# A change to a kernel

A Trainium2 kernel in raw Bass. Each change is traced through the code before it is run; then its result is given, and at the end why.

## The inputs

The reference program's inputs, by name, type and shape:

~~~text
x: float32 [32, 32, 512]
ctx_1024: float32 [32, 257, 512]
mask_Bx1xSxS2_bf1: bool [32, 1, 32, 257]
L0_xattn_Wq: float32 [512, 512]
L0_xattn_bq: float32 [512]
L0_xattn_Wk: float32 [512, 512]
L0_xattn_bk: float32 [512]
L0_xattn_Wv: float32 [512, 512]
L0_xattn_bv: float32 [512]
L0_xattn_Wo: float32 [512, 512]
L0_xattn_bo: float32 [512]
L0_xattn_rel_emb: float32 [2047, 16]
L0_attn_q_weight: float32 [512, 16, 32]
L0_attn_v_weight: float32 [512, 16, 32]
L0_attn_out_w: float32 [512, 512]
L0_attn_out_b: float32 [512]
L0_ffn_w_gate: int32 [1536, 512]
L0_ffn_w_up: int32 [1536, 512]
L0_ffn_w_down: int32 [512, 1536]
~~~

## The kernel

This version passes the check below. Parts that the changes do not touch are left out, as marked.

~~~python
import math
from contextlib import ExitStack
import concourse.bass as bass
from concourse import mybir
ALU = mybir.AluOpType
ACT = mybir.ActivationFunctionType
AX = mybir.AxisListType
F32 = mybir.dt.float32
F32R = mybir.dt.float32r
I32 = mybir.dt.int32
U8 = mybir.dt.uint8
P = 128
BANK = 512
Q32 = 32
HI, LO = 0, 1
PASSES = ((HI, HI), (HI, LO), (LO, HI))
def perceiver_kernel(
    nc, x, ctx_in, mask, wq, bq, wk, bk, wv, bv, wo, bo, rel_emb, q_weight, v_weight, out_w, out_b,
    w_gate, w_up, w_down, out,
):
    NB, T, D = x.shape
    S = ctx_in.shape[1]
    HD = q_weight.shape[2]
    H = q_weight.shape[1]
    HID = w_gate.shape[0]
    DC = D // P
    G = H * HD // P
    HG = P // HD
    TOK = NB * T
    NT = TOK // P
    SF = 2 * P
    SP_ = S + 1
    SC = 3 * P
    NPAIR = NB // 2
    NJ = HID // P
    MAX_REL = (rel_emb.shape[0] - 1) // 2
    RL = T + S - 1
    SCALE = float(HD) ** -0.5
    INV = 1.0 / math.sqrt(HD)
    WSCALE = 1.0 / 127.0
    EPS = 1e-5
    assert (T, HD, D, S, NB) == (Q32, Q32, BANK, SF + 1, Q32) and RL <= 288
    RLP = 288
    rel_dram = nc.dram_tensor("rel_scratch", (H, RLP), F32, kind="Internal").ap()
    vtail_dram = nc.dram_tensor("vtail_scratch", (NB, D), F32, kind="Internal").ap()
    with ExitStack() as keep:
        def sb(name, shape, dt=F32, stack=keep):
            return stack.enter_context(nc.sbuf_tensor(name, shape, dt))
        def sem(name):
            return keep.enter_context(nc.semaphore(name))
        bank = [keep.enter_context(nc.psum_tensor(f"bank{i}", [P, BANK], F32)) for i in range(8)]
# ... lines 52 to 57 left out
        mv = sb("mv", [P, NT, 2])
        ve = sb("ve", [P, NT])
# ... lines 60 to 74 left out
        V = sb("V", [P, 2, 4, D], F32, ph1)
# ... lines 76 to 82 left out
        PT = sb("PT", [P, 2, 3, BANK], F32, ph1)
# ... lines 84 to 102 left out
        vw = sb("vw", [P, DC, D], F32, ph2)
# ... lines 104 to 107 left out
        qw = sb("qw", [P, DC, D], F32, ph2)
# ... lines 109 to 112 left out
        q2n = sb("q2n", [P, NT, D], F32, ph2)
        mbd = sb("mbd", [P, G, P], F32, ph2)
# ... lines 115 to 120 left out
        lg2 = sb("lg2", [P, H, Q32], F32, ph2)
        e2 = sb("e2", [P, H, Q32], F32, ph2)
        p2 = sb("p2", [P, H, Q32], F32, ph2)
        p2T = sb("p2T", [P, H, Q32], F32, ph2)
# ... lines 125 to 127 left out
        pbd = sb("pbd", [P, H, 4, Q32], F32, ph2)
# ... lines 129 to 139 left out
        xh3 = sb("xh3", [P, NT, D], F32, ph3)
# ... lines 141 to 161 left out
        v_filled, v_made = sem("v_filled"), sem("v_made")
        s_filled, s_biased = sem("s_filled"), sem("s_biased")
# ... lines 164 to 166 left out
        o_filled, o_moved = sem("o_filled"), sem("o_moved")
        qbd_made, bm_made, ktail_made = sem("qbd_made"), sem("bm_made"), sem("ktail_made")
        ln_step, ln_var, ln_std, xh_made, xh_used = (
            sem(n) for n in ("ln_step", "ln_var", "ln_std", "xh_made", "xh_used"))
# ... lines 171 to 175 left out
        m_filled, m_made = sem("m_filled"), sem("m_made")
# ... lines 177 to 179 left out
        q2_filled, q2_made = sem("q2_filled"), sem("q2_made")
        qn_filled, qn_made = sem("qn_filled"), sem("qn_made")
        dq_made, l_filled, l_read, e2_made, p2T_made, pbd_made = (
            sem(n) for n in ("dq_made", "l_filled", "l_read", "e2_made", "p2T_made", "pbd_made"))
        l2_made = sem("l2_made")
        q2bd_made = sem("q2bd_made")
        z_filled, z_moved = sem("z_filled"), sem("z_moved")
# ... lines 187 to 191 left out
        fw_filled, fw_hi, fw_lo = sem("fw_filled"), sem("fw_hi"), sem("fw_lo")
# ... lines 193 to 195 left out
        out_stored = sem("out_stored")
        zero_made = sem("zero_made")
        N0 = DC + DC + 2
        block = keep.enter_context(nc.Block())
        def wait_alone(eng, s, value):
            eng.wait_ge(s, value)
            eng.sem_inc(passed, 1)
# ... lines 203 to 205 left out
            def w_nat(w):
                return w.rearrange("(c p) n -> p c n", p=P)
# ... lines 208 to 215 left out
            def load_ctx(q, par):
                for b in range(2):
                    sp.dma_start(ctxn[:, par, 2 * b:2 * b + 2, :],
                                 ctx_in[2 * q + b, 0:SF, :].rearrange("(c p) m -> p c m", p=P)
                                 ).then_inc(ctx_in_s[par], 16)
            def load_vtail(q):
                sp.dma_start(vtail[0:1, :, :],
                             vtail_dram[bass.ds(2 * q, 2), :].rearrange("(o b) n -> o b n", o=1)
                             ).then_inc(vtail_in, 16)
            def load_mask(q):
                for b in range(2):
                    for h in range(HG):
                        sp.dma_start(masku[h * T:(h + 1) * T, b, :], mask[2 * q + b, 0, :, :]
                                     ).then_inc(mask_in, 16)
# ... lines 230 to 244 left out
            def next_ctx(q, par):
                wait_alone(sp, split_filled, N0 + 8 * q + 4)
                load_ctx(q + 2, par)
            def step(p, par, ctx_more):
                wait_alone(sp, bm_made, 2 * p + 2)
                load_mask(p + 1)
                wait_alone(sp, o_filled, 2 * p + 2)
                load_vtail(p + 1)
                if ctx_more:
                    next_ctx(p + 2, par)
# ... lines 255 to 269 left out
            def load_w(j, par):
                sp.dma_start(w_int[:, par, 0, :], w_gate[bass.ds(j * P, P), :]).then_inc(wi_in[par], 16)
                sp.dma_start(w_int[:, par, 1, :], w_up[bass.ds(j * P, P), :]).then_inc(wi_in[par], 16)
                sp.dma_start(w_int[:, par, 2, :].rearrange("p (c k) -> p c k", c=DC),
                             w_down[:, bass.ds(j * P, P)].rearrange("(c p) k -> p c k", p=P)
                             ).then_inc(wi_in[par], 16)
# ... lines 276 to 295 left out
            def link(ins):
                step_n[0] += 1
                ins.then_inc(pool_step, 1)
                pool.wait_ge(pool_step, step_n[0])
# ... lines 300 to 393 left out
            def convert(n, j2, half, par):
                pool.wait_ge(wi_in[par], 48 * j2 + 48 * (half * NJ // 2 + 1))
                if not (isinstance(n, int) and n < 2):
                    wait_alone(pool, fw_filled, 3 * n - 3)
                pool.tensor_copy(w_f[:, par], w_int[:, par]).then_inc(wf_made, 1)
# ... lines 399 to 405 left out
        def _(pe):
            def mm3(dst, lhs, rhs, first, last):
                for n, (a, b) in enumerate(PASSES):
                    ins = pe.matmul(dst, lhs(a), rhs(b), start=first and n == 0, stop=last and n == 2)
                return ins
# ... lines 411 to 468 left out
            def turn(q, par, m):
                pe.wait_ge(lo_made, N0 + 8 * q + m - 1)
                for i in range(4):
                    ins = pe.transpose(bank[m % 2][:, i * P:(i + 1) * P],
                                       ctxn[:, par, i, m * P:(m + 1) * P], ident[:])
                ins.then_inc(split_filled, 1)
            def keys(q, g):
                pe.wait_ge(lo_made, N0 + 8 * q + 4 + max(g - 1, 0))
                for m in range(DC):
                    ins = mm3(bank[g % 2][:], lambda a: wkT[:, a, m, g * P:(g + 1) * P],
                              lambda b: ctxT[:, b, m, :], m == 0, m == DC - 1)
                ins.then_inc(split_filled, 1)
            def values(q, i, first):
                if not (first and i < 2):
                    pe.wait_ge(v_made, 4 * q + i - 1)
                for m in range(DC):
                    ins = mm3(bank[2 + i % 2][:], lambda a: ctxT[:, a, m, i * P:(i + 1) * P],
                              lambda b: wvT[:, b, m, :], m == 0, m == DC - 1)
                ins.then_inc(v_filled, 1)
            def scores(p, b, g, first):
                n = 2 * g + b
                if n == 0:
                    pe.wait_ge(lo_made, N0 + 8 * p + 8)
                    pe.wait_ge(qbd_made, p + 1)
                if not (first and n < 2):
                    pe.wait_ge(s_biased, 8 * p + n - 1)
                ins = mm3(bank[4 + n % 2][:, 0:SP_], lambda a: qbd[:, a, b, g, :],
                          lambda c: kT[:, c, g, b, :], True, True)
                ins.then_inc(s_filled, 1)
            def probs_turn(p, b, c):
                n = 3 * b + c
                if c == 0:
                    pe.wait_ge(norm_done, 2 * p + b + 1)
                if n >= 2:
                    pe.wait_ge(pt_made, 6 * p + n - 1)
                for g in range(G):
                    ins = pe.transpose(bank[(6, 5)[n % 2]][:, g * P:(g + 1) * P], Pn[:, b, g, c * P:(c + 1) * P],
                                       ident[:])
                ins.then_inc(pt_filled, 1)
            def attend(p, par, b, first):
                pe.wait_ge(pt_made, 6 * p + 3 * b + 3)
                if b == 0:
                    pe.wait_ge(v_made, 4 * p + 4)
                    vt_wait(p, par)
                if not (first and b == 0):
                    pe.wait_ge(o_moved, 2 * p + b)
                for g in range(G):
                    cols = slice(g * P, (g + 1) * P)
                    for c in range(3):
                        lhs = V[:, par, 2 * b + c, cols] if c < 2 else vtail[:, b, cols]
                        ins = pe.matmul(bank[7][:, cols], lhs, PT[:, b, c, cols], start=c == 0, stop=c == 2)
                ins.then_inc(o_filled, 1)
            def vt_wait(p, par):
                pe.wait_ge(vtail_in, 16 * p + 16)
            def ctx_wait(q, par):
                pe.wait_ge(ctx_in_s[par], 16 * q + 32 - 16 * par)
            def project(q, par):
                ctx_wait(q, par)
                for m in range(DC):
                    turn(q, par, m)
                for g in range(G):
                    keys(q, g)
                for i in range(4):
                    values(q, i, True)
            def step(p, par, first=False, more=True):
                q = p + 1
                for g in range(G):
                    scores(p, 0, g, first)
                    scores(p, 1, g, first)
                    keys(q, g)
                for i in range(4):
                    values(q, i, False)
                    probs_turn(p, i // 3, i % 3)
                if more:
                    ctx_wait(p + 2, par)
                    turn(p + 2, par, 0)
                probs_turn(p, 1, 1)
                if more:
                    turn(p + 2, par, 1)
                probs_turn(p, 1, 2)
                if more:
                    turn(p + 2, par, 2)
                attend(p, par, 0, first)
                if more:
                    turn(p + 2, par, 3)
                attend(p, par, 1, first)
            project(0, 0)
            ctx_wait(1, 1)
            for m in range(DC):
# ... lines 558 to 565 left out
            def turn_weight(n):
                nat, k = (wo_nat, ow_nat)[n // DC], n % DC
                if k == 0:
                    pe.wait_ge((w_b_in, ow_in)[n // DC], 16)
                if n >= 2:
                    pe.wait_ge(wt_made, n - 1)
                for c in range(DC):
                    ins = pe.transpose(bank[n % 2][:, c * P:(c + 1) * P], nat[:, c, k * P:(k + 1) * P], ident[:])
                ins.then_inc(wt_filled, 1)
            for g in range(G):
                scores(last, 0, g, False)
                scores(last, 1, g, False)
                turn_weight(g)
            for c in range(3):
                probs_turn(last, 0, c)
                turn_weight(4 + c)
            probs_turn(last, 1, 0)
            turn_weight(7)
            probs_turn(last, 1, 1)
            attend(last, 1, 0, False)
            probs_turn(last, 1, 2)
            pe.wait_ge(w_in2, 32)
            for g in range(G):
                cols = slice(g * P, (g + 1) * P)
                for k in range(DC):
                    ins = pe.matmul(bank[2][:, cols], vw[:, k, cols], qw[:, k, cols], start=k == 0, stop=k == DC - 1)
            ins.then_inc(m_filled, 1)
            attend(last, 1, 1, False)
            pe.wait_ge(m_made, 1)
            for g in range(G):
                pe.wait_ge(wt_made, 2 * DC + max(g - 1, 0))
# ... lines 597 to 607 left out
            def turn_x2(half):
                pe.wait_ge(xh_made, 8 + 4 * half + 4)
                for k in range(DC):
                    n = DC * half + k
                    if n >= 2:
                        pe.wait_ge(x2t_made, n - 1)
                    for c in range(4):
                        ins = pe.transpose(bank[n % 2][:, c * P:(c + 1) * P],
                                           xh[half][:, c, k * P:(k + 1) * P], ident[:])
                    ins.then_inc(x2t_filled, 1)
            def queries2(half):
                pe.wait_ge(x2t_made, 4 * half + 4)
                for g in range(G):
                    n = G * half + g
                    if n >= 2:
                        pe.wait_ge(q2_made, n - 1)
                    for k in range(DC):
                        ins = pe.matmul(bank[5 + n % 2][:], qw[:, k, g * P:(g + 1) * P],
                                        xn2T[:, k, half * BANK:(half + 1) * BANK], start=k == 0, stop=k == DC - 1)
                    ins.then_inc(q2_filled, 1)
            def turn_q2(i):
                pe.wait_ge(q2_made, 4 * (i // 4) + 4)
                if i >= 2:
                    pe.wait_ge(qn_made, i - 1)
                for g in range(G):
                    ins = pe.transpose(bank[(4, 7)[i % 2]][:, g * P:(g + 1) * P],
                                       q2T[:, g, i * P:(i + 1) * P], ident[:])
                ins.then_inc(qn_filled, 1)
            def logits2(i):
                pe.wait_ge(dq_made, i + 1)
                pe.wait_ge(q2bd_made, i + 1)
                if i == 0:
                    pe.wait_ge(x2t_made, 8)
                if i >= 2:
                    pe.wait_ge(l_read, i - 1)
                L = bank[i % 2]
                pe.matmul(L[:], halfneg[:], dq[:, i % 2].rearrange("p h s -> p (h s)"), start=True, stop=False,
                          skip_group_check=True)
                for n in range(4):
                    for g in range(G):
                        ins = pe.matmul(L[n * Q32:(n + 1) * Q32, g * P:(g + 1) * P],
                                        q2T[:, g, i * P + n * Q32:i * P + (n + 1) * Q32],
                                        q2bd[:, i % 2, g, n].rearrange("p h s -> p (h s)"),
                                        start=False, stop=g == G - 1, skip_group_check=True)
                ins.then_inc(l_filled, 1)
            def attend2(i):
                pe.wait_ge(pbd_made, i + 1)
                if i >= 1:
                    pe.wait_ge(z_moved, i)
                for h in range(H):
                    g, r = divmod(h, HG)
                    ins = pe.matmul(bank[2][r * Q32:(r + 1) * Q32, g * P:(g + 1) * P],
                                    q2n[:, i, h * HD:(h + 1) * HD], pbd[:, h].rearrange("p n t -> p (n t)"),
                                    start=True, stop=True, skip_group_check=True)
                ins.then_inc(z_filled, 1)
            def project2(i):
                pe.wait_ge(z_moved, i + 1)
                if i == 0:
                    pe.wait_ge(qn_made, NT)
                if i >= 2:
                    pe.wait_ge(x2_made, i - 1)
                for g in range(G):
                    ins = pe.matmul(bank[3 + i % 2][:], zT[:, g, :], w2[:, g, :], start=g == 0, stop=g == G - 1)
                ins.then_inc(y_filled, 1)
            turn_x2(0)
            queries2(0)
            turn_x2(1)
            for i in range(4):
                turn_q2(i)
            queries2(1)
            logits2(0)
            logits2(1)
            for i in range(4, 8):
                turn_q2(i)
            for i in range(NT):
                attend2(i)
                if i + 2 < NT:
                    logits2(i + 2)
                project2(i)
            def turn_x3(half):
                pe.wait_ge(xh_made, 16 + 4 * half + 4)
                if half == 0:
                    pe.wait_ge(q2_made, 8)
                else:
                    pe.wait_ge(x2_made, NT)
                    pe.wait_ge(x3_lo, 4)
                for k in range(DC):
                    if half == 0 and k >= 2:
                        pe.wait_ge(x3_lo, k - 1)
                    b = bank[4 + k] if half else bank[5 + k % 2]
                    for c in range(4):
                        ins = pe.transpose(b[:, c * P:(c + 1) * P], xh3[:, 4 * half + c, k * P:(k + 1) * P], ident[:])
                    ins.then_inc(x3_filled, 1)
            def weights(n, par, w, first=False):
                if w == 0:
                    pe.wait_ge(wf_made, n + 1)
                k = 3 * n + w
                if not (isinstance(n, int) and k < 2):
                    pe.wait_ge(fw_lo, k - 1)
                for c in range(DC):
                    ins = pe.transpose(bank[(3 * par + w) % 2][:, c * P:(c + 1) * P],
                                       w_f[:, par, w, c * P:(c + 1) * P], ident[:])
                ins.then_inc(fw_filled, 1)
            def gate_up(n, par, half, w, filled, freed):
                if w == 0:
                    pe.wait_ge(fw_lo, 3 * n + 3)
                if not (isinstance(n, int) and n < 1):
                    pe.wait_ge(freed, n)
                for k in range(DC):
                    ins = mm3(bank[2 + w][:], lambda a: wT[:, par, w, a, k * P:(k + 1) * P],
                              lambda b: xn3T[:, b, k, half * BANK:(half + 1) * BANK], k == 0, k == DC - 1)
                ins.then_inc(filled, 1)
            def down(n, par, first, last):
                pe.wait_ge(h_lo, n + 1)
                for t in range(4):
                    ins = mm3(bank[4 + t][:], lambda a: hT[:, par, a, t * P:(t + 1) * P],
                              lambda b: wT[:, par, 2, b, :], first, last)
                ins.then_inc(d_done, 1)
            def ffn_step(n, par, half, prev, first_down=False, more=True):
                if more:
                    weights(n + 1, 1 - par, 0)
                gate_up(n, par, half, 0, g_filled, g_made)
                if more:
                    weights(n + 1, 1 - par, 1)
                gate_up(n, par, half, 1, u_filled, h_made)
                if more:
                    weights(n + 1, 1 - par, 2)
                if prev:
                    down(n - 1, 1 - par, first_down, False)
# ... lines 737 to 759 left out
        def _(act):
# ... lines 761 to 792 left out
            def turn_hi(q, m):
                act.wait_ge(split_filled, N0 + 8 * q + m + 1)
                act.copy(ctxT[:, HI, m, :], bank[m % 2][:]).then_inc(hi_made, 1)
            def keys_hi(q, g):
                act.wait_ge(split_filled, N0 + 8 * q + 4 + g + 1)
                act.activation(kT[:, HI, g, :, 0:SF], bank[g % 2][:].rearrange("p (b s) -> p b s", b=2),
                               ACT.Identity, bias=bkc[:, g:g + 1]).then_inc(hi_made, 1)
            def values_out(q, par, i):
                act.wait_ge(v_filled, 4 * q + i + 1)
                act.copy(V[:, par, i, :], bank[2 + i % 2][:]).then_inc(v_made, 1)
            def exps(p, b):
                act.wait_ge(max_made, 2 * p + b + 1)
                for g in range(G):
                    act.activation(Pn[:, b, g, 0:S], Pn[:, b, g, 0:S], ACT.Exp, bias=nmax[:, b, g:g + 1],
                                   accum_out=ssum[:, b, g:g + 1]).then_inc(exp_done, 1)
            def out_move(p, b):
                act.wait_ge(o_filled, 2 * p + b + 1)
                for h in range(HG):
                    rows = slice(h * Q32, (h + 1) * Q32)
                    src = bank[7][rows, :].rearrange("p (g h t) -> p g h t", g=G, h=HG)[:, :, h, :]
                    ins = act.copy(oT[rows, :, :, bass.ds(2 * p + b, 1)], src.unsqueeze(3))
                ins.then_inc(o_moved, 1)
            for m in range(DC):
                turn_hi(0, m)
# ... lines 817 to 820 left out
            for m in range(DC):
                turn_hi(1, m)
            def step(p, par, more=True):
                for g in range(3):
                    keys_hi(p + 1, g)
                exps(p, 0)
                keys_hi(p + 1, 3)
                exps(p, 1)
                for i in range(4):
                    values_out(p + 1, 1 - par, i)
                if more:
                    for m in range(3):
                        turn_hi(p + 2, m)
                out_move(p, 0)
                if more:
                    turn_hi(p + 2, 3)
                out_move(p, 1)
# ... lines 838 to 845 left out
            def weight_out(n):
                dst, k = (woT, owT, w2)[n // DC], n % DC
                act.wait_ge(wt_filled, n + 1)
                act.copy(dst[:, k, :], bank[n % 2][:]).then_inc(wt_made, 1)
# ... lines 850 to 859 left out
            def sqrt_(half, n):
                act.wait_ge(ln_var, n)
                act.activation(std[:, 4 * half:4 * half + 4], ve[:, 4 * half:4 * half + 4], ACT.Sqrt
                               ).then_inc(ln_std, 1)
            def x2t_out(half):
                for k in range(DC):
                    n = DC * half + k
                    act.wait_ge(x2t_filled, n + 1)
                    act.copy(xn2T[:, k, half * BANK:(half + 1) * BANK], bank[n % 2][:]).then_inc(x2t_made, 1)
            def q2_out(half):
                for g in range(G):
                    n = G * half + g
                    act.wait_ge(q2_filled, n + 1)
                    act.copy(q2T[:, g, half * BANK:(half + 1) * BANK], bank[5 + n % 2][:]).then_inc(q2_made, 1)
            def qn_out(i):
                act.wait_ge(qn_filled, i + 1)
                act.copy(q2n[:, i, :], bank[(4, 7)[i % 2]][:]).then_inc(qn_made, 1)
            def z_out(i):
                act.wait_ge(z_filled, i + 1)
                if i >= 1:
                    act.wait_ge(y_filled, i)
                act.copy(zT[:].rearrange("p g c -> p (g c)"), bank[2][:]).then_inc(z_moved, 1)
            def x3_out(half):
                for k in range(DC):
                    n = DC * half + k
                    act.wait_ge(x3_filled, n + 1)
                    b = bank[4 + k] if half else bank[5 + k % 2]
                    act.copy(xn3T[:, HI, k, half * BANK:(half + 1) * BANK], b[:]).then_inc(x3_hi, 1)
            sqrt_(0, 2)
            sqrt_(1, 3)
            x2t_out(0)
            q2_out(0)
            x2t_out(1)
            for i in range(4):
                qn_out(i)
            q2_out(1)
            for i in range(4, 8):
                qn_out(i)
            act.wait_ge(zero_made, 3)
            for i in range(NT):
                act.wait_ge(l2_made, i + 1)
                act.activation(e2[:], lg2[:], ACT.Exp, scale=2.0 * INV).then_inc(e2_made, 1)
                if i >= 1:
                    z_out(i - 1)
                act.wait_ge(p2T_made, i + 1)
                for n in range(4):
                    rows = slice(n * Q32, (n + 1) * Q32)
                    ins = act.copy(pbd[rows, :, n, :], p2T[rows, :, :])
                ins.then_inc(pbd_made, 1)
                if i == 5:
                    sqrt_(0, 4)
            z_out(NT - 1)
            x3_out(0)
            def w_hi(n, par, w):
                act.wait_ge(fw_filled, 3 * n + w + 1)
                if w == 2 and not (isinstance(n, int) and n < 2):
                    act.wait_ge(d_done, n - 1)
                act.copy(wT[:, par, w, HI, :], bank[(3 * par + w) % 2][:]).then_inc(fw_hi, 1)
            def ffn_step(n, par, more=True, turned=False):
                if more:
                    w_hi(n + 1, 1 - par, 0)
# ... lines 921 to 943 left out
        def _(dve):
            ln_n = [0]
            xh_n = [0]
            def link(ins):
                ln_n[0] += 1
                ins.then_inc(ln_step, 1)
                dve.wait_ge(ln_step, ln_n[0])
            def newton(r):
                link(dve.reciprocal(r0[:, r], std[:, r]))
                link(dve.tensor_tensor(r1[:, r], r0[:, r], r0[:, r], ALU.mult))
                link(dve.tensor_tensor(r2[:, r], r1[:, r], ve[:, r], ALU.mult))
                link(dve.tensor_scalar(r1[:, r], r2[:, r], -0.5, 1.5, ALU.mult, ALU.add))
                link(dve.tensor_tensor(rstd[:, r], r1[:, r], r0[:, r], ALU.mult))
# ... lines 957 to 993 left out
            def turn_lo(q, m):
                dve.wait_ge(hi_made, N0 + 8 * q + m + 1)
                dve.tensor_tensor(ctxT[:, LO, m, :], bank[m % 2][:], ctxT[:, HI, m, :].bitcast(F32), ALU.subtract
                                  ).then_inc(lo_made, 1)
            def keys_lo(q, g):
                dve.wait_ge(hi_made, N0 + 8 * q + 4 + g + 1)
                dve.scalar_tensor_tensor(kT[:, LO, g, :, 0:SF], bank[g % 2][:].rearrange("p (b s) -> p b s", b=2),
                                         bkc[:, g:g + 1], kT[:, HI, g, :, 0:SF].bitcast(F32),
                                         ALU.add, ALU.subtract).then_inc(lo_made, 1)
            def bias_in_(p, b, g):
                n = 2 * g + b
                dve.wait_ge(s_filled, 8 * p + n + 1)
                if g == 0:
                    dve.wait_ge(bm_made, 2 * p + b + 1)
                dve.tensor_tensor(Pn[:, b, g, 0:S], bank[4 + n % 2][:, 0:S], biasmask[:, b, g, :], ALU.add
                                  ).then_inc(s_biased, 1)
            def maxes(p, b):
                dve.wait_ge(s_biased, 8 * p + 7 + b)
                dve.tensor_reduce(nmax[:, b, :], Pn[:, b, :, 0:S], AX.X, ALU.max, negate=True).then_inc(max_made, 1)
            def norm(p, b):
                dve.wait_ge(exp_done, 8 * p + 4 * b + 4)
                dve.reciprocal(rsum[:, b, :], ssum[:, b, :]).then_inc(rs_made, 1)
                dve.wait_ge(rs_made, 2 * p + b + 1)
                for g in range(G):
                    ins = dve.tensor_scalar(Pn[:, b, g, 0:S], Pn[:, b, g, 0:S], rsum[:, b, g:g + 1], None, ALU.mult)
                ins.then_inc(norm_done, 1)
            def probs_out(p, n):
                dve.wait_ge(pt_filled, 6 * p + n + 1)
                dve.tensor_copy(PT[:, n // 3, n % 3, :], bank[(6, 5)[n % 2]][:]).then_inc(pt_made, 1)
            for m in range(DC):
                turn_lo(0, m)
            for g in range(G):
                keys_lo(0, g)
            for m in range(DC):
                turn_lo(1, m)
            def step(p, keys_more=True, turn_more=True):
                for g in range(G):
                    bias_in_(p, 0, g)
                    bias_in_(p, 1, g)
                    if keys_more and g < 3:
                        keys_lo(p + 1, g)
                maxes(p, 0)
                maxes(p, 1)
                if keys_more:
                    keys_lo(p + 1, 3)
                norm(p, 0)
                for n in range(6):
                    if turn_more and n >= 4:
                        turn_lo(p + 2, n - 4)
                    probs_out(p, n)
                    if n == 0:
                        norm(p, 1)
                if turn_more:
                    turn_lo(p + 2, 2)
                    turn_lo(p + 2, 3)
            with dve.Fori(0, NPAIR - 2) as p:
                step(p)
            step(NPAIR - 2, turn_more=False)
            step(NPAIR - 1, keys_more=False, turn_more=False)
            dve.wait_ge(m_filled, 1)
            dve.scalar_tensor_tensor(mbd[:], bank[2][:].rearrange("p (g c) -> p g c", g=G), INV,
                                     blockmask[:].unsqueeze(1).to_broadcast([P, G, P]), ALU.mult, ALU.mult
                                     ).then_inc(m_made, 1)
            dve.wait_ge(o_moved, 2 * NPAIR)
            for g in range(G):
                dve.tensor_scalar(oT2[:, g, :], oT2[:, g, :], bvc[:, g:g + 1], None, ALU.add).then_inc(ob_made, 1)
            def ln_tiles(half, dst, stds):
                lo = 4 * half
                for i in range(lo, lo + 4):
                    ins = dve.bn_aggr(mv[:, i, :], stats[:, i, :])
                link(ins)
                r = slice(lo, lo + 4)
                dve.tensor_scalar(ve[:, r], mv[:, r, 1], EPS, None, ALU.add).then_inc(ln_var, 1)
                dve.wait_ge(ln_std, stds)
                newton(r)
                for i in range(lo, lo + 4):
                    dve.tensor_scalar(dst[:, i - lo, :], xres[:, i, :], mv[:, i, 0:1], rstd[:, i:i + 1],
                                      ALU.subtract, ALU.mult).then_inc(xh_made, 1)
            for i in range(NT):
                dve.wait_ge(r1_filled, i + 1)
                dve.wait_ge(xb_made, i + 1)
                dve.tensor_tensor(xres[:, i, :], bank[2 + i % 2][:], xres[:, i, :], ALU.add).then_inc(x1_made, 1)
                dve.wait_ge(x1_made, i + 1)
                link(dve.bn_stats(stats[:, i, :], xres[:, i, :]))
# ... lines 1078 to 1081 left out
            def link2(ins):
                steps[0] += 1
                ins.then_inc(dve2, 1)
                dve.wait_ge(dve2, steps[0])
            def hs(ap):
                return ap.unsqueeze(2).to_broadcast([P, H, Q32])
            def norms(i):
                dve.wait_ge(qn_made, i + 1)
                link2(dve.tensor_tensor(sq[:], q2n[:, i, :], q2n[:, i, :], ALU.mult))
                link2(dve.tensor_reduce(qsq[:], sq[:].rearrange("p (h d) -> p h d", h=H), AX.X, ALU.add))
                if i >= 2:
                    dve.wait_ge(l_filled, i - 1)
                dve.tensor_tensor(dq[:, i % 2], hs(qsq[:]), eye32[:].unsqueeze(1).to_broadcast([P, H, Q32]),
                                  ALU.mult).then_inc(dq_made, 1)
                link2(dve.tensor_scalar(hqsq[:, i % 2], qsq[:], -0.5, None, ALU.mult))
            def block2_out(i):
                dve.wait_ge(y_filled, i + 1)
                dve.wait_ge(xb_made, NT + i + 1)
                dve.tensor_tensor(xres[:, i, :], bank[3 + i % 2][:], xres[:, i, :], ALU.add).then_inc(x2_made, 1)
                dve.wait_ge(x2_made, i + 1)
                link(dve.bn_stats(stats[:, i, :], xres[:, i, :]))
            norms(0)
            norms(1)
            for i in range(NT):
                dve.wait_ge(l_filled, i + 1)
                dve.tensor_tensor(lg[:], bank[i % 2][:].rearrange("p (h s) -> p h s", h=H), hs(hqsq[:, i % 2]),
                                  ALU.add).then_inc(l_read, 1)
                dve.wait_ge(l_read, i + 1)
                link2(dve.tensor_reduce(m2[:], lg[:], AX.X, ALU.max))
                dve.tensor_tensor(lg2[:], lg[:], hs(m2[:]), ALU.subtract).then_inc(l2_made, 1)
                if i + 2 < NT:
                    norms(i + 2)
                dve.wait_ge(e2_made, i + 1)
                link2(dve.tensor_reduce(s2[:], e2[:], AX.X, ALU.add))
                link2(dve.reciprocal(rs2[:], s2[:]))
                link2(dve.tensor_tensor(p2[:], e2[:], hs(rs2[:]), ALU.mult))
                if i:
                    dve.wait_ge(pbd_made, i)
                dve.transpose(p2T[:].rearrange("p h s -> p (h s)"), p2[:].rearrange("p h s -> p (h s)")
                              ).then_inc(p2T_made, 1)
                if i >= 1:
                    block2_out(i - 1)
                if i == 5:
                    ln_tiles(0, xh3[:, 0:4], 4)
            block2_out(NT - 1)
            def x3_low(half):
                cols = slice(half * BANK, (half + 1) * BANK)
                for k in range(DC):
                    b = bank[4 + k] if half else bank[5 + k % 2]
                    dve.wait_ge(x3_hi, 4 * half + k + 1)
                    dve.tensor_tensor(xn3T[:, LO, k, cols], b[:], xn3T[:, HI, k, cols].bitcast(F32),
                                      ALU.subtract).then_inc(x3_lo, 1)
            x3_low(0)
            def w_lo(n, par, w):
                dve.wait_ge(fw_hi, 3 * n + w + 1)
                dve.tensor_tensor(wT[:, par, w, LO, :], bank[(3 * par + w) % 2][:], wT[:, par, w, HI, :].bitcast(F32),
                                  ALU.subtract).then_inc(fw_lo, 1)
# ... lines 1139 to 1171 left out
_INS = ["x", "ctx_1024", "mask_Bx1xSxS2_bf1", "L0_xattn_Wq", "L0_xattn_bq", "L0_xattn_Wk", "L0_xattn_bk",
        "L0_xattn_Wv", "L0_xattn_bv", "L0_xattn_Wo", "L0_xattn_bo", "L0_xattn_rel_emb", "L0_attn_q_weight",
        "L0_attn_v_weight", "L0_attn_out_w", "L0_attn_out_b", "L0_ffn_w_gate", "L0_ffn_w_up", "L0_ffn_w_down"]
_OUTS = [((32, 32, 512), "float32")]
def kernel(**inputs):
# ... lines 1177 to 1181 left out
    for name in _INS:
# ... lines 1183 to 1186 left out
        args.append(nc.dram_tensor(f"in_{name}", a.shape, mybir.dt.from_np(a.dtype), kind="ExternalInput").ap())
    for i, (shape, dtype) in enumerate(_OUTS):
        args.append(nc.dram_tensor(f"out_{i}", shape, mybir.dt.from_np(_np.dtype(dtype)), kind="ExternalOutput").ap())
# ... lines 1190 to 1193 left out
~~~

## The check

Each version is built for the chip and then run in the instruction-level simulator with its race detector on. The run must end, and the outputs must be finite and agree with the reference within bounds. A version can fail by a data race, a semaphore race, a deadlock, NaN or inf, wrong values, a read of memory that it has not written, or a refusal by the build. The simulator fills memory that was never written with NaN and refuses most reads of bytes that still belong to an earlier tile. The race detector takes semaphore waits and drains, with what follows from them, as order. Queue order serves between TensorE's matmuls and transposes, except in the row-tile case below; on another engine it does not order a compute instruction's write after an earlier compute instruction's read, whatever the distance. It also counts as data races, when nothing orders them, two engines on one PSUM bank and 32-partition quadrant, reads included; two matmuls from different row tiles of one tiling mode into one bank and quadrant; and two Pool instructions in which different Q7 cores both read or both write the same 16 partitions, the cores being counted from each operand's start partition. A wait on an engine's compute instruction covers its earlier compute instructions. Most reads of SBUF or PSUM bytes last written under another tensor's name are refused, padding included.

## Change 1, to the kernel above

~~~diff
--- before.py
+++ after.py
@@ -196,6 +196,10 @@
         out_stored = sem("out_stored")
         zero_made = sem("zero_made")
         N0 = DC + DC + 2
+        QN_BANK = (4, 7, 4, 7, 6, 7, 6, 7)
+        O_BANK = (7, 2)
+        KEYS_AFTER = (1, 3, 6, 7)
+        ORDER = ((0, 0), (1, 0), (0, 1), (1, 1), (0, 2), (0, 3), (1, 2), (1, 3))
         block = keep.enter_context(nc.Block())
         def wait_alone(eng, s, value):
             eng.wait_ge(s, value)
@@ -485,8 +489,8 @@
                     ins = mm3(bank[2 + i % 2][:], lambda a: ctxT[:, a, m, i * P:(i + 1) * P],
                               lambda b: wvT[:, b, m, :], m == 0, m == DC - 1)
                 ins.then_inc(v_filled, 1)
-            def scores(p, b, g, first):
-                n = 2 * g + b
+            def scores(p, n, first):
+                b, g = ORDER[n]
                 if n == 0:
                     pe.wait_ge(lo_made, N0 + 8 * p + 8)
                     pe.wait_ge(qbd_made, p + 1)
@@ -505,18 +509,20 @@
                     ins = pe.transpose(bank[(6, 5)[n % 2]][:, g * P:(g + 1) * P], Pn[:, b, g, c * P:(c + 1) * P],
                                        ident[:])
                 ins.then_inc(pt_filled, 1)
-            def attend(p, par, b, first):
+            def attend(p, par, b, first=False, more=True):
                 pe.wait_ge(pt_made, 6 * p + 3 * b + 3)
                 if b == 0:
                     pe.wait_ge(v_made, 4 * p + 4)
                     vt_wait(p, par)
-                if not (first and b == 0):
-                    pe.wait_ge(o_moved, 2 * p + b)
+                else:
+                    pe.wait_ge(v_made, 4 * p + (8 if more else 4))
+                if b == 0 and not first:
+                    pe.wait_ge(o_moved, 2 * p)
                 for g in range(G):
                     cols = slice(g * P, (g + 1) * P)
                     for c in range(3):
                         lhs = V[:, par, 2 * b + c, cols] if c < 2 else vtail[:, b, cols]
-                        ins = pe.matmul(bank[7][:, cols], lhs, PT[:, b, c, cols], start=c == 0, stop=c == 2)
+                        ins = pe.matmul(bank[O_BANK[b]][:, cols], lhs, PT[:, b, c, cols], start=c == 0, stop=c == 2)
                 ins.then_inc(o_filled, 1)
             def vt_wait(p, par):
                 pe.wait_ge(vtail_in, 16 * p + 16)
@@ -532,10 +538,12 @@
                     values(q, i, True)
             def step(p, par, first=False, more=True):
                 q = p + 1
-                for g in range(G):
-                    scores(p, 0, g, first)
-                    scores(p, 1, g, first)
-                    keys(q, g)
+                for n in range(8):
+                    scores(p, n, first)
+                    if n in KEYS_AFTER:
+                        keys(q, KEYS_AFTER.index(n))
+                if not first:
+                    pe.wait_ge(o_moved, 2 * p)
                 for i in range(4):
                     values(q, i, False)
                     probs_turn(p, i // 3, i % 3)
@@ -551,7 +559,7 @@
                 attend(p, par, 0, first)
                 if more:
                     turn(p + 2, par, 3)
-                attend(p, par, 1, first)
+                attend(p, par, 1)
             project(0, 0)
             ctx_wait(1, 1)
             for m in range(DC):
@@ -573,8 +581,8 @@
                     ins = pe.transpose(bank[n % 2][:, c * P:(c + 1) * P], nat[:, c, k * P:(k + 1) * P], ident[:])
                 ins.then_inc(wt_filled, 1)
             for g in range(G):
-                scores(last, 0, g, False)
-                scores(last, 1, g, False)
+                scores(last, 2 * g, False)
+                scores(last, 2 * g + 1, False)
                 turn_weight(g)
             for c in range(3):
                 probs_turn(last, 0, c)
@@ -582,15 +590,15 @@
             probs_turn(last, 1, 0)
             turn_weight(7)
             probs_turn(last, 1, 1)
-            attend(last, 1, 0, False)
+            attend(last, 1, 0)
             probs_turn(last, 1, 2)
             pe.wait_ge(w_in2, 32)
             for g in range(G):
                 cols = slice(g * P, (g + 1) * P)
                 for k in range(DC):
-                    ins = pe.matmul(bank[2][:, cols], vw[:, k, cols], qw[:, k, cols], start=k == 0, stop=k == DC - 1)
+                    ins = pe.matmul(bank[3][:, cols], vw[:, k, cols], qw[:, k, cols], start=k == 0, stop=k == DC - 1)
             ins.then_inc(m_filled, 1)
-            attend(last, 1, 1, False)
+            attend(last, 1, 1, more=False)
             pe.wait_ge(m_made, 1)
             for g in range(G):
                 pe.wait_ge(wt_made, 2 * DC + max(g - 1, 0))
@@ -630,7 +638,7 @@
                 if i >= 2:
                     pe.wait_ge(qn_made, i - 1)
                 for g in range(G):
-                    ins = pe.transpose(bank[(4, 7)[i % 2]][:, g * P:(g + 1) * P],
+                    ins = pe.transpose(bank[QN_BANK[i]][:, g * P:(g + 1) * P],
                                        q2T[:, g, i * P:(i + 1) * P], ident[:])
                 ins.then_inc(qn_filled, 1)
             def logits2(i):
@@ -663,7 +671,7 @@
             def project2(i):
                 pe.wait_ge(z_moved, i + 1)
                 if i == 0:
-                    pe.wait_ge(qn_made, NT)
+                    pe.wait_ge(qn_made, 4)
                 if i >= 2:
                     pe.wait_ge(x2_made, i - 1)
                 for g in range(G):
@@ -674,20 +682,20 @@
             turn_x2(1)
             for i in range(4):
                 turn_q2(i)
-            queries2(1)
             logits2(0)
             logits2(1)
-            for i in range(4, 8):
-                turn_q2(i)
+            queries2(1)
             for i in range(NT):
                 attend2(i)
+                if i < 4:
+                    turn_q2(4 + i)
                 if i + 2 < NT:
                     logits2(i + 2)
                 project2(i)
             def turn_x3(half):
                 pe.wait_ge(xh_made, 16 + 4 * half + 4)
                 if half == 0:
-                    pe.wait_ge(q2_made, 8)
+                    pe.wait_ge(qn_made, NT)
                 else:
                     pe.wait_ge(x2_made, NT)
                     pe.wait_ge(x3_lo, 4)
@@ -709,8 +717,7 @@
                                        w_f[:, par, w, c * P:(c + 1) * P], ident[:])
                 ins.then_inc(fw_filled, 1)
             def gate_up(n, par, half, w, filled, freed):
-                if w == 0:
-                    pe.wait_ge(fw_lo, 3 * n + 3)
+                pe.wait_ge(fw_lo, 3 * n + w + 1)
                 if not (isinstance(n, int) and n < 1):
                     pe.wait_ge(freed, n)
                 for k in range(DC):
@@ -719,6 +726,7 @@
                 ins.then_inc(filled, 1)
             def down(n, par, first, last):
                 pe.wait_ge(h_lo, n + 1)
+                pe.wait_ge(fw_lo, 3 * n + 3)
                 for t in range(4):
                     ins = mm3(bank[4 + t][:], lambda a: hT[:, par, a, t * P:(t + 1) * P],
                               lambda b: wT[:, par, 2, b, :], first, last)
@@ -809,7 +817,7 @@
                 act.wait_ge(o_filled, 2 * p + b + 1)
                 for h in range(HG):
                     rows = slice(h * Q32, (h + 1) * Q32)
-                    src = bank[7][rows, :].rearrange("p (g h t) -> p g h t", g=G, h=HG)[:, :, h, :]
+                    src = bank[O_BANK[b]][rows, :].rearrange("p (g h t) -> p g h t", g=G, h=HG)[:, :, h, :]
                     ins = act.copy(oT[rows, :, :, bass.ds(2 * p + b, 1)], src.unsqueeze(3))
                 ins.then_inc(o_moved, 1)
             for m in range(DC):
@@ -821,9 +829,10 @@
             for m in range(DC):
                 turn_hi(1, m)
             def step(p, par, more=True):
-                for g in range(3):
-                    keys_hi(p + 1, g)
+                keys_hi(p + 1, 0)
+                keys_hi(p + 1, 1)
                 exps(p, 0)
+                keys_hi(p + 1, 2)
                 keys_hi(p + 1, 3)
                 exps(p, 1)
                 for i in range(4):
@@ -866,19 +875,30 @@
                     n = DC * half + k
                     act.wait_ge(x2t_filled, n + 1)
                     act.copy(xn2T[:, k, half * BANK:(half + 1) * BANK], bank[n % 2][:]).then_inc(x2t_made, 1)
-            def q2_out(half):
-                for g in range(G):
+            def q2_out(half, groups):
+                for g in groups:
                     n = G * half + g
                     act.wait_ge(q2_filled, n + 1)
                     act.copy(q2T[:, g, half * BANK:(half + 1) * BANK], bank[5 + n % 2][:]).then_inc(q2_made, 1)
             def qn_out(i):
                 act.wait_ge(qn_filled, i + 1)
-                act.copy(q2n[:, i, :], bank[(4, 7)[i % 2]][:]).then_inc(qn_made, 1)
+                act.copy(q2n[:, i, :], bank[QN_BANK[i]][:]).then_inc(qn_made, 1)
             def z_out(i):
                 act.wait_ge(z_filled, i + 1)
                 if i >= 1:
                     act.wait_ge(y_filled, i)
                 act.copy(zT[:].rearrange("p g c -> p (g c)"), bank[2][:]).then_inc(z_moved, 1)
+            def exps2(i):
+                act.wait_ge(l2_made, i + 1)
+                act.activation(e2[:], lg2[:], ACT.Exp, scale=2.0 * INV).then_inc(e2_made, 1)
+            def pbd_out(i):
+                act.wait_ge(p2T_made, i + 1)
+                if i >= 1:
+                    act.wait_ge(z_filled, i)
+                for n in range(4):
+                    rows = slice(n * Q32, (n + 1) * Q32)
+                    ins = act.copy(pbd[rows, :, n, :], p2T[rows, :, :])
+                ins.then_inc(pbd_made, 1)
             def x3_out(half):
                 for k in range(DC):
                     n = DC * half + k
@@ -888,27 +908,26 @@
             sqrt_(0, 2)
             sqrt_(1, 3)
             x2t_out(0)
-            q2_out(0)
+            q2_out(0, range(G))
             x2t_out(1)
             for i in range(4):
                 qn_out(i)
-            q2_out(1)
-            for i in range(4, 8):
-                qn_out(i)
+            q2_out(1, (0,))
+            exps2(0)
+            q2_out(1, (1,))
             act.wait_ge(zero_made, 3)
+            pbd_out(0)
+            q2_out(1, (2, 3))
             for i in range(NT):
-                act.wait_ge(l2_made, i + 1)
-                act.activation(e2[:], lg2[:], ACT.Exp, scale=2.0 * INV).then_inc(e2_made, 1)
-                if i >= 1:
-                    z_out(i - 1)
-                act.wait_ge(p2T_made, i + 1)
-                for n in range(4):
-                    rows = slice(n * Q32, (n + 1) * Q32)
-                    ins = act.copy(pbd[rows, :, n, :], p2T[rows, :, :])
-                ins.then_inc(pbd_made, 1)
+                if i < 4:
+                    qn_out(4 + i)
+                if i + 1 < NT:
+                    exps2(i + 1)
                 if i == 5:
                     sqrt_(0, 4)
-            z_out(NT - 1)
+                z_out(i)
+                if i + 1 < NT:
+                    pbd_out(i + 1)
             x3_out(0)
             def w_hi(n, par, w):
                 act.wait_ge(fw_filled, 3 * n + w + 1)
@@ -1000,15 +1019,15 @@
                 dve.scalar_tensor_tensor(kT[:, LO, g, :, 0:SF], bank[g % 2][:].rearrange("p (b s) -> p b s", b=2),
                                          bkc[:, g:g + 1], kT[:, HI, g, :, 0:SF].bitcast(F32),
                                          ALU.add, ALU.subtract).then_inc(lo_made, 1)
-            def bias_in_(p, b, g):
-                n = 2 * g + b
+            def bias_in_(p, n):
+                b, g = ORDER[n]
                 dve.wait_ge(s_filled, 8 * p + n + 1)
                 if g == 0:
                     dve.wait_ge(bm_made, 2 * p + b + 1)
                 dve.tensor_tensor(Pn[:, b, g, 0:S], bank[4 + n % 2][:, 0:S], biasmask[:, b, g, :], ALU.add
                                   ).then_inc(s_biased, 1)
             def maxes(p, b):
-                dve.wait_ge(s_biased, 8 * p + 7 + b)
+                dve.wait_ge(s_biased, 8 * p + 6 + 2 * b)
                 dve.tensor_reduce(nmax[:, b, :], Pn[:, b, :, 0:S], AX.X, ALU.max, negate=True).then_inc(max_made, 1)
             def norm(p, b):
                 dve.wait_ge(exp_done, 8 * p + 4 * b + 4)
@@ -1027,12 +1046,14 @@
             for m in range(DC):
                 turn_lo(1, m)
             def step(p, keys_more=True, turn_more=True):
-                for g in range(G):
-                    bias_in_(p, 0, g)
-                    bias_in_(p, 1, g)
-                    if keys_more and g < 3:
-                        keys_lo(p + 1, g)
-                maxes(p, 0)
+                for n in range(8):
+                    bias_in_(p, n)
+                    if keys_more and n in (1, 3):
+                        keys_lo(p + 1, n // 2)
+                    if n == 5:
+                        maxes(p, 0)
+                if keys_more:
+                    keys_lo(p + 1, 2)
                 maxes(p, 1)
                 if keys_more:
                     keys_lo(p + 1, 3)
@@ -1051,24 +1072,28 @@
             step(NPAIR - 2, turn_more=False)
             step(NPAIR - 1, keys_more=False, turn_more=False)
             dve.wait_ge(m_filled, 1)
-            dve.scalar_tensor_tensor(mbd[:], bank[2][:].rearrange("p (g c) -> p g c", g=G), INV,
+            dve.scalar_tensor_tensor(mbd[:], bank[3][:].rearrange("p (g c) -> p g c", g=G), INV,
                                      blockmask[:].unsqueeze(1).to_broadcast([P, G, P]), ALU.mult, ALU.mult
                                      ).then_inc(m_made, 1)
             dve.wait_ge(o_moved, 2 * NPAIR)
             for g in range(G):
                 dve.tensor_scalar(oT2[:, g, :], oT2[:, g, :], bvc[:, g:g + 1], None, ALU.add).then_inc(ob_made, 1)
-            def ln_tiles(half, dst, stds):
+            def ln_start(half):
                 lo = 4 * half
                 for i in range(lo, lo + 4):
                     ins = dve.bn_aggr(mv[:, i, :], stats[:, i, :])
                 link(ins)
-                r = slice(lo, lo + 4)
-                dve.tensor_scalar(ve[:, r], mv[:, r, 1], EPS, None, ALU.add).then_inc(ln_var, 1)
+                dve.tensor_scalar(ve[:, lo:lo + 4], mv[:, lo:lo + 4, 1], EPS, None, ALU.add).then_inc(ln_var, 1)
+            def ln_end(half, dst, stds):
+                lo = 4 * half
                 dve.wait_ge(ln_std, stds)
-                newton(r)
+                newton(slice(lo, lo + 4))
                 for i in range(lo, lo + 4):
                     dve.tensor_scalar(dst[:, i - lo, :], xres[:, i, :], mv[:, i, 0:1], rstd[:, i:i + 1],
                                       ALU.subtract, ALU.mult).then_inc(xh_made, 1)
+            def ln_tiles(half, dst, stds):
+                ln_start(half)
+                ln_end(half, dst, stds)
             for i in range(NT):
                 dve.wait_ge(r1_filled, i + 1)
                 dve.wait_ge(xb_made, i + 1)
@@ -1085,10 +1110,11 @@
                 dve.wait_ge(dve2, steps[0])
             def hs(ap):
                 return ap.unsqueeze(2).to_broadcast([P, H, Q32])
-            def norms(i):
+            def squares(i):
                 dve.wait_ge(qn_made, i + 1)
                 link2(dve.tensor_tensor(sq[:], q2n[:, i, :], q2n[:, i, :], ALU.mult))
                 link2(dve.tensor_reduce(qsq[:], sq[:].rearrange("p (h d) -> p h d", h=H), AX.X, ALU.add))
+            def norms(i):
                 if i >= 2:
                     dve.wait_ge(l_filled, i - 1)
                 dve.tensor_tensor(dq[:, i % 2], hs(qsq[:]), eye32[:].unsqueeze(1).to_broadcast([P, H, Q32]),
@@ -1100,8 +1126,9 @@
                 dve.tensor_tensor(xres[:, i, :], bank[3 + i % 2][:], xres[:, i, :], ALU.add).then_inc(x2_made, 1)
                 dve.wait_ge(x2_made, i + 1)
                 link(dve.bn_stats(stats[:, i, :], xres[:, i, :]))
-            norms(0)
-            norms(1)
+            for i in range(2):
+                squares(i)
+                norms(i)
             for i in range(NT):
                 dve.wait_ge(l_filled, i + 1)
                 dve.tensor_tensor(lg[:], bank[i % 2][:].rearrange("p (h s) -> p h s", h=H), hs(hqsq[:, i % 2]),
@@ -1110,7 +1137,7 @@
                 link2(dve.tensor_reduce(m2[:], lg[:], AX.X, ALU.max))
                 dve.tensor_tensor(lg2[:], lg[:], hs(m2[:]), ALU.subtract).then_inc(l2_made, 1)
                 if i + 2 < NT:
-                    norms(i + 2)
+                    squares(i + 2)
                 dve.wait_ge(e2_made, i + 1)
                 link2(dve.tensor_reduce(s2[:], e2[:], AX.X, ALU.add))
                 link2(dve.reciprocal(rs2[:], s2[:]))
@@ -1119,10 +1146,14 @@
                     dve.wait_ge(pbd_made, i)
                 dve.transpose(p2T[:].rearrange("p h s -> p (h s)"), p2[:].rearrange("p h s -> p (h s)")
                               ).then_inc(p2T_made, 1)
+                if i + 2 < NT:
+                    norms(i + 2)
                 if i >= 1:
                     block2_out(i - 1)
                 if i == 5:
-                    ln_tiles(0, xh3[:, 0:4], 4)
+                    ln_start(0)
+                if i == 6:
+                    ln_end(0, xh3[:, 0:4], 4)
             block2_out(NT - 1)
             def x3_low(half):
                 cols = slice(half * BANK, (half + 1) * BANK)
~~~

### Trace

1. The hunks, in order.
 - Constants QN_BANK, O_BANK, KEYS_AFTER, ORDER.
 - `scores`: n to (b, g) through ORDER; banks 4 and 5, `s_biased`.
 - `attend`: b=1 moves from bank 7 to bank 2, with a new `v_made` wait; `o_moved` is waited only at b=0.
 - PE `step`: new score/key interleave; an `o_moved` wait before `values`.
 - Last pair: flat score indices; the m product moves from bank 2 to bank 3.
 - `turn_q2`: QN_BANK. `project2(0)`: `qn_made` 4, was 8. `queries2(1)` moves after the first two `logits2`; `turn_q2(4..7)` go into the NT loop. `turn_x3(0)` waits `qn_made` 8.
 - `gate_up` and `down`: finer `fw_lo` waits.
 - ACT: `out_move` bank, `keys_hi`/`exps` order, `q2_out` split, `exps2`, `pbd_out`, new loop.
 - DVE: `bias_in_`, `maxes` thresholds, m read from bank 3, `ln_tiles` split, `norms` split into `squares` and `norms`.

2. Is kT overwritten while scores still read it? ORDER puts g=0 at n=0,1; g=1 at 2,3; g=2 at 4,6; g=3 at 5,7. `KEYS_AFTER = (1, 3, 6, 7)` issues keys 0 after n=1, keys 1 after 3, keys 2 after 6, keys 3 after 7. `keys_hi` waits for each `split_filled`, so all reads of that g precede it on TensorE, where matmuls complete in order. Closed for the columns 0:SF. The Pool writer of the tail column, of `qbd` and of `biasmask` is left out. Only (1,2) has a later count than before (7 against 6), so a per-group `s_filled` wait there would matter. No printed line has one.

3. Score banks: n writes bank 4+n%2 after `s_biased >= 8p+n-1`, which is the read of n-2. For p=1, n=7 the value is 14, i.e. bias n=5 of that pair. Closed. Bank 5 is also used by `probs_turn`: its c=0 waits `norm_done`, and norm follows all eight bias reads. The next pair's n=1 follows `attend(p,...,1)`, which waited `pt_made` 6p+6. Closed.

4. `maxes(p,0)` at 8p+6: the b=0 positions are n=0,2,4,5, so count 6 is exact. `maxes(p,1)` at 8p+8 includes n=7. The `g == 0` waits on `bm_made` fall at n=0 and n=1, before every later use of that b.

5. Can the three queues lock in a pair? DVE runs bias 0,1, klo0, bias 2,3, klo1, bias 4,5, maxes0, bias 6,7, klo2, maxes1, klo3. ACT runs khi0, khi1, exps0, khi2, khi3, exps1. PE keys 2 needs `lo_made` N0+8q+5 (klo0) and keys 3 needs klo1, both before DVE bias 4. Score 7 needs bias 5. exps0 needs maxes0, which needs only scores up to 5; klo2 needs khi2, after exps0. Nothing points backward. Banks 0 and 1 keep their g-2 wait.

6. Bank 2 is shared by values and the b=1 attention. Pair 0: values(1,0..3) fill banks 2 and 3, ACT raises `v_made` to 8, and `attend(0,0,1)` waits 4*0+8 = 8, so the bank 2 reads are over. Pair 1: `pe.wait_ge(o_moved, 2 * p)` = 2 stands before values(2,0), after out_move(0,1) read bank 2. Middle pair p=7: 14 moves, pairs 0 to 6 complete. p=14: values(15) give v_made 64 = 4*14+8. Last p=15: values do not run; `more=False` waits 64, and attend b=0 waited `o_moved` 30, so bank 2 was emptied. Bank 7 at b=0 has the same 2p wait. ACT runs values_out before out_move, so no cycle forms.

7. The m product in bank 3: its last values read is covered by `v_made` 64 in `attend(last, 1, 0)`. DVE reads bank 3 and raises `m_made`. The later users of banks 2 and 3, partly left out, form x1 from oT2. DVE waits `o_moved` 32 before making oT2, and PE waits `m_made`. The omitted lines must show the `ob_made` wait; nothing printed removes it.

8. QN banks. turn_q2(4) writes bank 6 after `q2_made` 8, so queries n=5 and 7 have been read out. turn_q2(5) on bank 7 waits `qn_made` 4, the read of tile 3. turn_q2(6) on bank 6 waits 5, the read of tile 4. turn_q2(7) waits 6, the read of tile 5. `project2(1)` first uses bank 4, and project2(0) waited `qn_made` 4, covering tile 2. turn_x3(0) uses banks 5 and 6: PE already waited `q2_made` 8 in turn_q2(4), and `qn_made` 8 covers tile 6. turn_x3(1) uses 4 to 7, covered by `x2_made` 8, `x3_lo` 4 and those.

9. Does block 2 start? PE: turn_q2 0..3, logits 0, 1, queries 4..7. Query n=7 waits `q2_made` 6. ACT: qn 0..3, q2_out(4), exps2(0), q2_out(5). exps2(0) needs `l2_made` 1, DVE iteration 0, needing only logits 0, already issued. DVE squares(2) waits `qn_made` 3, given. pbd_out(0) needs `p2T_made` 1, given after `e2_made` 1. Then q2_out(6,7) and PE attend2(0). `q2bd_made` comes from Pool lines left out; a Pool wait on `q2_made` 8 before tile 0 would lock here, and is not visible.

10. Middle trip i=3. ACT: qn_out(7) after turn_q2(7), which follows attend2(3) with pbd_out(3) done in trip 2. exps2(4) needs `l2_made` 5, DVE trip 4, which needs logits2(4) (PE trip 2) and the end of DVE trip 3. That needs `y_filled` 3 (project2(2), after z_out(2)) and `pbd_made` 3. Present. DVE squares(5) in trip 3 waits `qn_made` 6, from ACT trip 1. Then z_out(3) with `y_filled` 3, pbd_out(4) with `z_filled` 4. Last trip 7: only z_out(7). No cycle.

11. Overwrites in that loop. e2: exps2(i+1) waits `l2_made` i+2, and DVE's linked p2 of trip i precedes it. pbd: `act.wait_ge(z_filled, i)` closes the read by attend2(i-1). p2T: DVE waits `pbd_made` i. lg2: trip i+1 writes after `e2_made` i+1. qsq: norms ends in a link2, which covers the dq multiply in front, so squares(i+3) is ordered behind it. dq: `l_filled` i+1 covers the read by logits2(i). hqsq: read before `l_read` i+1, which was waited. exps2(0) now precedes `zero_made` 3; it touches e2 and lg2, both wholly written, while pbd is still written after that wait.

12. The split layernorm: ln_start(0) at i=5 raises `ln_var` to 4. ACT trip 5 runs exps2(6), which needs DVE trip 6 only up to l2, then sqrt_(0,4). DVE trip 6 must pass block2_out(5), i.e. z_out(5), which follows that sqrt. ln_end then waits `ln_std` 4. No loop, and block2_out(5) touches stats tile 5, not mv or ve of tiles 0 to 3. Stats 0 to 3 exist by trip 5.

13. FFN. gate_up w=0 reads wT slot 0 at `fw_lo` 3n+1, w=1 at 3n+2; down reads slot 2 at 3n+3. For n=0 these are 1, 2, 3. `x3_low(0)` precedes the w_lo calls, so `fw_lo` 1 also orders xn3T half 0 and the bank 3 read by block2_out. In step n PE has already waited 3n+2 for weights(n+1, 0), and slot reuse still keys on `fw_filled` and `d_done`. The rest of `ffn_step` is left out; h_lo still gates down into banks 4 to 7.

14. No printed fault remains. The riskiest new access is attention b=1 in bank 2 between two rounds of values, closed by `v_made` 4p+8 and by `pe.wait_ge(o_moved, 2 * p)`. The residual risk lies in Pool lines left out, for the moved score order and for q2bd. The forecast is a pass.

Verdict before the run: it passes the check (chance of passing: 84 in 100).

### Result

The version passed the check.

## Why change 1 passed

A near version failed with a data race:

~~~text
PsumBankConflict: PSUM bank conflict (core 0): DVE READ(bank2) and the earlier PE WRITE(bank2) both use PSUM bank 2, partitions 0-31, and nothing orders them: the earlier instruction is PE instruction #3166 and engine DVE is only synchronized with PE instructions through #3156.
Prior Instruction I-2571 :  PE Matmult out=[dt.float32@bank2_set+384:[[512, 128], [1, 128]]] in=[dt.float32@PT_set+1920:[[3072, 128], [1, 128]], dt.float32@V_set+3456:[[4096, 128], [1, 128]]] start_tensor_calc=True stop_tensor_calc=False tile_size=(128, 128) tile_position=(0, 0) 
[cut]
~~~

From that version to this one (the hunks that bear on the fault; 16 others are left out):

~~~diff
--- before.py
+++ after.py
@@ -596,5 +597,5 @@
                 cols = slice(g * P, (g + 1) * P)
                 for k in range(DC):
-                    ins = pe.matmul(bank[2][:, cols], vw[:, k, cols], qw[:, k, cols], start=k == 0, stop=k == DC - 1)
+                    ins = pe.matmul(bank[3][:, cols], vw[:, k, cols], qw[:, k, cols], start=k == 0, stop=k == DC - 1)
             ins.then_inc(m_filled, 1)
             attend(last, 1, 1, more=False)
@@ -1062,5 +1073,5 @@
             step(NPAIR - 1, keys_more=False, turn_more=False)
             dve.wait_ge(m_filled, 1)
-            dve.scalar_tensor_tensor(mbd[:], bank[2][:].rearrange("p (g c) -> p g c", g=G), INV,
+            dve.scalar_tensor_tensor(mbd[:], bank[3][:].rearrange("p (g c) -> p g c", g=G), INV,
                                      blockmask[:].unsqueeze(1).to_broadcast([P, G, P]), ALU.mult, ALU.mult
                                      ).then_inc(m_made, 1)
~~~

The change moves the b=1 attention into bank 2 (`O_BANK = (7, 2)`). In the last pair, PE computes the m product, raises `m_filled`, and issues `attend(last, 1, 1, more=False)` with no wait on `m_made` before it. DVE reads the m product after `dve.wait_ge(m_filled, 1)`. The two must therefore use different banks, and `bank[3]` in both the m matmul and the `mbd` read achieves this.

The near version kept `bank[2]` in both lines. Its message pins the pair. The output at bank2+384 is g=3. The `PT_set+1920` operand is 1536 + 384, so b=1, c=0. The `V_set+3456` operand is 2048 + 1024 + 384, so par=1, chunk 2. That is the tenth of the attention's twelve matmuls, ten after #3156, so #3156 is likely the m product's last one, which carries `m_filled`. The attention also starts with `start=True` over columns DVE has yet to read.

The deciding rule is in the message and in the Trainium skill's PSUM page: two engines on one bank and quadrant need an order. Before the change the attention wrote `bank[7]`, which protected the m product in `bank[2]`. Bank 3's last `values` read is covered by `v_made` 64 at `attend(last, 1, 0)`.

On a chip. No chip run of this version is shown, and a pass in the simulator leaves that open.

The trace in hindsight. The forecast was right. Step 7 comes nearest to the point the near run tests: it orders bank 3 through `v_made` 64 and the DVE read. It never says that `attend(last, 1, 1)` runs between `m_filled` and `m_made`, or that bank 2 would have collided. Step 14 ranks the bank 2 reuse between rounds of `values` as the main risk, which is closed as stated. Step 2 (tail column, `qbd`, `biasmask`), step 7 (`ob_made`), step 9 (a Pool wait for `q2bd`) and step 13 (the rest of `ffn_step`) rested on left-out lines. The pass settles, for the simulator, that none of these fails.

To carry over. When an accumulator moves to another PSUM bank, list every product that sits in that bank awaiting another engine's read, the one-off code after the loop included, and check that the new writer waits for that read.
